# A change to a kernel

A Trainium2 kernel in raw Bass. Each change is traced through the code before it is run; then its result is given, and at the end why.

## The inputs

The reference program's inputs, by name, type and shape:

~~~text
x: float32 [8, 256, 128]
ctx_1024: float32 [8, 512, 128]
mask_SxS2_bk1: bool [256, 512]
L0_attn_Wq: float32 [128, 128]
L0_attn_bq: float32 [128]
L0_attn_Wk: float32 [128, 128]
L0_attn_bk: float32 [128]
L0_attn_Wv: float32 [128, 128]
L0_attn_bv: float32 [128]
L0_attn_Wo: float32 [128, 128]
L0_attn_bo: float32 [128]
L0_xattn_q_w: float32 [128, 128]
L0_xattn_q_b: float32 [128]
L0_xattn_k_w: float32 [128, 128]
L0_xattn_k_b: float32 [128]
L0_xattn_v_w: float32 [128, 128]
L0_xattn_v_b: float32 [128]
L0_xattn_o_w: float32 [128, 128]
L0_xattn_o_b: float32 [128]
L0_ffn_Wg: float32 [128, 8]
L0_ffn_bg: float32 [8]
L0_ffn_We: float32 [8, 128, 128]
L0_ffn_be: float32 [8, 128]
L1_attn_w_in: float32 [384, 128]
L1_attn_b_in: float32 [384]
L1_attn_w_out: float32 [128, 128]
L1_attn_b_out: float32 [128]
L1_xattn_Wq: float32 [128, 128]
L1_xattn_Wk: float32 [128, 128]
L1_xattn_Wv: float32 [128, 128]
L1_xattn_Wo: float32 [128, 128]
L1_xattn_lambda_param: float32 []
L1_xattn_ln1_g: float32 [128]
L1_xattn_ln1_b: float32 [128]
L1_xattn_ln2_g: float32 [128]
L1_xattn_ln2_b: float32 [128]
L1_xattn_ffn_w1: float32 [128, 512]
L1_xattn_ffn_b1: float32 [512]
L1_xattn_ffn_w2: float32 [512, 128]
L1_xattn_ffn_b2: float32 [128]
L1_ffn_w_up: float32 [512, 128]
L1_ffn_w_down: float32 [128, 512]
~~~

## The kernel

This version passes the check below. Parts that the changes do not touch are left out, as marked.

~~~python
from contextlib import ExitStack
from dataclasses import dataclass, field
import numpy as np
import concourse.bass as bass
from concourse import mybir
F32 = mybir.dt.float32
BF16 = mybir.dt.bfloat16
U8 = mybir.dt.uint8
ALU = mybir.AluOpType
ACT = mybir.ActivationFunctionType
AX = mybir.AxisListType
P = 128
B, S, D, SK = 8, 256, 128, 512
TQ, TK = S // P, SK // P
NE, FF = 8, 512
FC = FF // P
PARTS = 3
Q_OF = (0, 0, 0, 1, 2, 1)
K_OF = (1, 2, 0, 0, 0, 1)
NPROD = len(Q_OF)
NEG_MAX = -1.0e30
NEG_EXP = -3.0e38
LN_EPS, DEN_EPS, RMS_EPS = 1e-5, 1e-6, 1e-8
VW = 32
ZROWS = 2
HEADS = (16, 16, 16, 8)
HD = tuple(D // h for h in HEADS)
KEYS = (S, SK, S, SK)
GROUPS = tuple(h // 4 for h in HEADS)
# ... lines 30 to 36 stand in the diff
WIDE_ROWS = 64 + HALF_ROWS
LANES, SLOTS, WIDES, OUTS, OB, QN, MROWS = 3, 3, 2, 3, 1, 3, 4
CHAIN_OF = ("to0", "to1", "to2", "to3", "end")
PHASE_OF = {"to0": 0, "to1": 1, "to2": 2, "to3": 3}
ENGINES = ("pe", "act", "dve", "pool", "sp")
SEEN = 0.15
MAX_PE, MAX_DVE = (0, 0.23, 0.22, 0.23), (0, 0.68, 0.72, 0.62)
EXP_PE, EXP_BY, AV_PE = (0.3, 0.46, 0.36, 0.3), (0.62, 0.6, 0.5, 0.6), (1.2, 1.0, 0.8, 1.0)
NM_POOL, TURN_PE, TURN_DVE, KEEP_ACT = 1.2, 0.22, 0.28, 0.58
# ... lines 46 to 52 stand in the diff
    return [("dve", "stats" + n, 0.8, before), ("pool", "root" + n, 1.6, ("stats" + n,)), ("act", "rows" + n, 0.8, ("root" + n,)),
            ("pe", "turned" + n, 0.28, ("rows" + n,)), ("act", "turned kept" + n, 0.35, ("turned" + n,))]
def take_steps(p):
    norm = norm_steps("", () if p == 0 else ("updated",) if p != 2 else ("expert 3 kept",))
# ... lines 57 to 70 left out
    last = ("spread 0", "spread 1") if not early else ("k spread 0", "k spread 1", "q spread 0", "q spread 1")
    return steps + [("sp", "stack", 2.4, last)]
# ... lines 73 to 78 left out
for _i in range(4):
# ... lines 80 to 110 left out
class Run:
# ... lines 112 to 114 left out
    old: object = None
    new: object = None
    before: dict = field(default_factory=dict)
    last: object = None
    at: dict = field(default_factory=dict)
    spread: float = 0.0
@dataclass(eq=False)
class Event:
    kind: str
    core: object = None
    g: int = 0
    i: int = 0
# ... lines 127 to 133 stand in the diff
    never = 1e9
    free = {e: 0.0 for e in ENGINES}
    order = {e: [] for e in ENGINES}
    runs = []
    lane_free = [0.0] * LANES
    todo = [("to0", b, 0.0, None) for b in range(B)]
    slot_free, wide_free, out_free, query_free = [0.0] * SLOTS, [0.0] * WIDES, [0.0] * OUTS, [0.0] * QN
    query_of, query_before = {}, {}
    query_run = [None] * QN
    stacked, max_cores, exp_cores = [], [], []
# ... lines 144 to 147 left out
    exp_made, av_done, keep_done = [], [], []
    slot_users, wide_users, out_users = [[] for _ in range(SLOTS)], [[] for _ in range(WIDES)], [[] for _ in range(OUTS)]
    exp_queue, av_queue, keep_queue = [], [], []
    max_core = exp_core = None
    exp_next = 0
# ... lines 153 to 157 left out
    def chain_ready(run, step, t):
        _, name, _, needs = step
        last = run.last
# ... lines 161 to 181 left out
    while done < B:
        assert t < 3000, "the plan does not end"
        for l in range(LANES):
            if lane_free[l] <= t and (not by_lane[l] or FREES_LANE[by_lane[l][-1].name] in by_lane[l][-1].at):
                found = [c for c in todo if c[2] <= t]
                if found:
                    c = min(found, key=lambda c: c[1])
                    todo.remove(c)
                    name, b, _, old = c
# ... lines 191 to 200 left out
        if exp_core is None or exp_next == EXP_UNITS[exp_core.p] * GROUPS[exp_core.p]:
            found = [c for c in stacked if c not in exp_cores and (c.stacked if c.p == 0 else c.rows[0]) <= t]
            if found:
                exp_core = min(found, key=lambda c: (c.p > 0, max_cores.index(c) if c.p else c.b))
                exp_cores.append(exp_core)
                exp_next = 0
        for e in ENGINES:
# ... lines 208 to 219 left out
            if e == "pe":
                n = len(bank_used)
                bank = n < 2 or bank_used[n - 2] <= t
                if bank and turn_queue and turn_queue[0].core.nm[turn_queue[0].g] <= t:
                    found.append((RANK["turn"], 0, "turn", None, turn_queue[0]))
                elif bank and max_core and max_core.maxima < MAX_UNITS[max_core.p] * GROUPS[max_core.p]:
                    found.append((RANK["max"], 0, "max", None, None))
                u = len(exp_made)
                if exp_core and exp_next < EXP_UNITS[exp_core.p] * GROUPS[exp_core.p]:
                    g = exp_next // EXP_UNITS[exp_core.p]
                    if (u < 2 or exp_made[u - 2] <= t) and (exp_core.p == 0 or exp_core.rows[g] <= t):
# ... lines 231 to 238 stand in the diff
                if (x.core.p > 0) == (e == "act") and x.made <= t and (x.n < PROBS or (x.n - PROBS) // QUAD < len(av_done) and av_done[(x.n - PROBS) // QUAD] <= t):
                    found.append((RANK["exp"], 0, "exp", None, x))
            if e == "act" and keep_queue:
                k = keep_queue[0]
                if k.made <= t and (k.core.out >= 0 or min(out_free) <= t):
                    found.append((RANK["keep"], 0, "keep", None, k))
# ... lines 245 to 250 left out
            if e == "sp" and row_queue and row_queue[0].made <= t:
                found.append((RANK["row"], 0, "row", None, row_queue[0]))
# ... lines 253 to 255 left out
            if kind == "chain":
                _, name, us, _ = what
                at_step[e][run.lane] += 1
                order[e].append((t, Event(name, run=run)))
                end = t + us
# ... lines 261 to 307 left out
            elif kind == "max":
# ... lines 309 to 313 left out
                if ev.kind == "turn":
                    row = Event("row", ev.core, ev.g, 0, ev.n)
# ... lines 316 to 319 left out
            elif kind == "nm":
# ... lines 321 to 323 left out
                free[e] = t + NM_POOL
                ev.core.nm[ev.g] = t + NM_POOL + SEEN
            elif kind == "row":
                ev = row_queue.pop(0)
                order[e].append((t, ev))
                free[e] = t + ROW_SP * (1 if ev.core.p < 3 else 2)
                ev.core.rows[ev.g] = free[e] + ROW_LANDS
                row_landed.append(free[e] + ROW_LANDS)
            elif kind == "exp" and e == "pe":
                core, j, u = exp_core, exp_next, len(exp_made)
                ev = Event("exp", core, j // EXP_UNITS[core.p], j % EXP_UNITS[core.p], u)
                exp_next += 1
                exp_made.append(never)
                order[e].append((t, ev))
                free[e] = t + EXP_PE[core.p]
                ev.made = free[e] + SEEN
                exp_queue.append(ev)
                if exp_next == EXP_UNITS[core.p] * GROUPS[core.p] - EARLY:
                    todo.append((CHAIN_OF[core.p + 1], core.b, t, core))
# ... lines 343 to 352 stand in the diff
                order[e].append((t, ev))
                free[e] = t + EXP_BY[ev.core.p]
                exp_made[ev.n] = free[e] + SEEN
            elif kind == "av":
                ev = av_queue.pop(0)
                order[e].append((t, ev))
# ... lines 359 to 371 stand in the diff
                    ev.core.out = take(out_free)
                    out_users[ev.core.out].append(ev.core)
# ... lines 374 to 381 stand in the diff
        for run in lane:
            run.before = dict(seen)
            seen[run.name] += 1
    return order, runs, exp_cores, query_of, query_before, slot_users, wide_users, out_users
ORDER, RUNS, EXP_CORES, QUERY_OF, QUERY_BEFORE, SLOT_USERS, WIDE_USERS, OUT_USERS = plan()
MADE_BY, MADE = [], []
for _, _e in ORDER["pe"]:
# ... lines 389 to 400 stand in the diff
MROW_DMAS = (0, 2, 2, 4)
MROW_TO = [16 * sum(MROW_DMAS[e.core.p] for e in TURNS[n % MROWS:n + 1:MROWS]) for n in range(len(TURNS))]
STACK_DMAS = (4, 4, 4, 5)
SLOT_BEFORE, WIDE_BEFORE, OUT_BEFORE, STACK_TO = {}, {}, {}, {}
for _before, _users in ((SLOT_BEFORE, SLOT_USERS), (WIDE_BEFORE, WIDE_USERS), (OUT_BEFORE, OUT_USERS)):
    for _cores in _users:
        for _i, _c in enumerate(_cores):
            _before[_c] = _cores[_i - 1] if _i else None
for _cores in SLOT_USERS:
    for _i, _c in enumerate(_cores):
        STACK_TO[_c] = 16 * sum(STACK_DMAS[c.p] for c in _cores[:_i + 1])
OLD_RUN = {r.old: r for r in RUNS if r.old}
def run_before(run, names):
    run = run.last
    while run and run.name not in names:
        run = run.last
    return run
def counted(**per):
    return lambda run: sum(n * run.before[name] for name, n in per.items())
# ... lines 420 to 451 left out
def weave(lanes):
    at = [next(lane, None) for lane in lanes]
    while any(t is not None for t in at):
        i = min((t, i) for i, t in enumerate(at) if t is not None)[1]
        at[i] = next(lanes[i], None)
# ... lines 457 to 463 left out
        if e.run not in begun:
# ... lines 465 to 469 left out
def decoder(nc, x, ctxT, maskq, maskk, weights, columns, rows_in, experts_bias, out):
    with ExitStack() as ctx:
# ... lines 472 to 479 left out
        def sbs(n, name, shape, dt=F32):
            return [sb(f"{name}{i}", shape, dt) for i in range(n)]
# ... lines 482 to 485 left out
        ident = sb("ident", [P, P])
# ... lines 487 to 489 left out
        first = sb("first", [P, NE, NE])
# ... lines 491 to 495 left out
        keep = sb("keep", [P, 1])
# ... lines 497 to 500 left out
        X = sbs(B, "X", [P, TQ, D])
        QP = sbs(SLOTS, "QP", [P, 16, S], BF16)
        QW = sbs(WIDES, "QW", [P, 8, S], BF16)
        KS = sbs(SLOTS, "KS", [P, 8, SK], BF16)
        V = sbs(SLOTS, "V", [P, TK, 16, VW])
        KV = sbs(SLOTS, "KV", [P, 16, VW])
        qf = sbs(SLOTS, "qf", [P, P])
        mx = sbs(SLOTS, "mx", [P, TQ, 16])
# ... lines 509 to 515 stand in the diff
        scratch = sbs(LANES, "scratch", [P, PARTS * (S + SK)], BF16)
        hn = sbs(LANES, "hn", [P, TQ, D])
        hT = sbs(LANES, "hT", [P, S])
        An = sbs(LANES, "An", [P, TQ, D])
        stats = sbs(LANES, "stats", [P, TQ, 6])
        mv = sbs(LANES, "mv", [P, TQ, 2])
        rstd = sbs(LANES, "rstd", [P, TQ])
        nshift = sbs(LANES, "nshift", [P, TQ])
        rms = sbs(LANES, "rms", [P, TQ])
        ssum = sbs(LANES, "ssum", [P, TQ])
        rden = sbs(LANES, "rden", [P, TQ * 16])
        gl = sbs(LANES, "gl", [P, TQ, NE])
        gm = sbs(LANES, "gm", [P, TQ])
        gsum = sbs(LANES, "gsum", [P, TQ])
        grec = sbs(LANES, "grec", [P, TQ])
        gp = sbs(LANES, "gp", [P, TQ, NE])
        rank = sbs(LANES, "rank", [P, TQ, NE])
        gate = sbs(LANES, "gate", [P, TQ, NE])
# ... lines 534 to 546 left out
        bounce = [nc.dram_tensor(f"bounce{l}", (NPROD + ZROWS, P, S + SK), BF16, kind="Internal").ap() for l in range(LANES)]
        mb = psum("mb", [P, 2, 512])
        eb = psum("eb", [P, 2, 512])
        ob = psum("ob", [P, OB, 512])
        side = psum("side", [P, LANES, 512])
# ... lines 552 to 555 left out
        slot_init, values_init = sem("slot_init"), sem("values_init")
        dve_step, pool_step = sem("dve_step"), sem("pool_step")
        max_scores, max_used, nm_ready = sem("max_scores"), sem("max_used"), sem("nm_ready")
        exp_scores, av_done, out_kept = sem("exp_scores"), sem("av_done"), sem("out_kept")
# ... lines 560 to 569 left out
        an_ready, at_ready = sems(LANES, "an_ready", "at_ready")
        gexp_in, gexp_out, gate_ready, gateT_ready, experts_used = sems(LANES, "gexp_in", "gexp_out", "gate_ready", "gateT_ready", "experts_used")
        ffn_kept, acc_biased, sq_ready, rms_sum, rms_root = sems(LANES, "ffn_kept", "acc_biased", "sq_ready", "rms_sum", "rms_root")
        def w(name, lo=0, n=None):
            a, b = W_COLS[name]
            return W[:, a + lo:(a + lo + n) if n else b]
        def row(name):
            return rows[:, R_COLS[name][0]:R_COLS[name][1]]
        def c(name, i=0):
            return col[:, C_COLS[name] + i:C_COLS[name] + i + 1]
        def q_of(core, h, n=1):
            return QW[core.wide][0:WIDE_ROWS, h:h + n] if core.p == 3 else QP[core.slot][:, h:h + n]
# ... lines 582 to 588 stand in the diff
            old = SLOT_BEFORE[run.new]
            if old:
                eng.wait_ge(av_done, UNITS_TO[old])
        class Chain:
# ... lines 593 to 599 left out
            def link(self, ins, plain=False):
                self.done(ins)
                self.wait()
                if plain:
                    wait_alone(self.eng)
# ... lines 605 to 608 left out
        def _(sp):
# ... lines 610 to 616 left out
            sp.dma_start(rows[:], rows_in.to_broadcast([P, R_TOTAL])).then_inc(const_in, 16)
# ... lines 618 to 630 left out
            def spread(l, part, of, lo, n):
                at = [i for i in range(NPROD) if of[i] == part]
                every = at[1] - at[0] if len(at) > 1 else 1
                dst = bounce[l][at[0]:at[-1] + 1:every].rearrange("c p t -> p c t")[:, :, lo:lo + n]
                sp.dma_start(dst, parts[l][:, part, lo:lo + n].unsqueeze(1).to_broadcast([P, len(at), n])).then_inc(bounce_in[l], 16)
# ... lines 636 to 643 left out
            def chain_steps(run):
# ... lines 645 to 651 left out
                n, slot = KEYS[p], core.slot
                if p in (1, 3):
                    yield "ctx load"
                    last = run_before(run, ("to1", "to3"))
                    if last:
                        sp.wait_ge(lane_free[l], N_RUNS(last) + 1)
# ... lines 658 to 662 left out
                last = run_before(run, ("to0", "to1", "to2", "to3"))
                if last:
                    sp.wait_ge(stack_in[last.new.slot], STACK_TO[last.new])
# ... lines 666 to 681 left out
                sp.wait_ge(slot_init, slot + 1)
                slot_emptied(sp, run)
                if p == 3 and WIDE_BEFORE[core]:
                    sp.wait_ge(av_done, UNITS_TO[WIDE_BEFORE[core]])
                back = bounce[l].rearrange("c (d h) t -> (c d) h t", h=HEADS[p])
                for r in range(2):
                    if p == 3:
                        sp.dma_start(QW[core.wide][64 * r:64 * r + HALF_ROWS], back[HALF_ROWS * r:HALF_ROWS * (r + 1), :, 0:S]).then_inc(stack_in[slot], 16)
                        sp.dma_start(KS[slot][64 * r:64 * r + HALF_ROWS, :, 0:SK], back[HALF_ROWS * r:HALF_ROWS * (r + 1), :, S:S + n]).then_inc(stack_in[slot], 16)
                    else:
                        sp.dma_start(QP[slot][64 * r:64 * r + 64, r::2, :], back[0:64, r::2, 0:S]).then_inc(stack_in[slot], 16)
                        sp.dma_start(KS[slot][64 * r:64 * r + HALF_ROWS, :, 0:n], back[0:HALF_ROWS, r::2, S:S + n]).then_inc(stack_in[slot], 16)
                if p == 3:
                    sp.dma_start(QW[core.wide][HALF_ROWS:64], back[NPROD * 16:NPROD * 16 + 16, :, 0:S]).then_inc(stack_in[slot], 16)
            def row_of_maxima(e):
# ... lines 697 to 700 left out
                sp.wait_ge(stack_in[core.slot], STACK_TO[core])
                if core.p == 3:
                    for j in range(4):
                        at = HALF_ROWS + 2 * PARTS * (j % 2)
                        sp.dma_start(QW[core.wide][at:at + PARTS, 4 * g + j, :], row_[PARTS * j:PARTS * (j + 1), :]).then_inc(mrow_in[ring], 16)
                else:
                    for r in range(2):
                        at = 64 * r + HALF_ROWS
                        sp.dma_start(QP[core.slot][at:at + MAX_ROWS, 4 * g + r:4 * g + 4:2, :],
                                     row_[:].unsqueeze(1).to_broadcast([MAX_ROWS, 2, S])).then_inc(mrow_in[ring], 16)
# ... lines 711 to 713 left out
        def _(pool):
            chain = Chain(pool, pool_step)
            link, done = chain.link, chain.done
            G = nc.gpsimd
# ... lines 718 to 740 left out
            G.memset(ssum[0][:], 0.0).then_inc(pool_const, 2)
# ... lines 742 to 749 left out
            def shift(run):
                l = run.lane
                link(G.tensor_scalar(nshift[l][:], mv[l][:, :, 0], -1.0, None, ALU.mult))
                G.tensor_tensor(nshift[l][:], nshift[l][:], rstd[l][:], ALU.mult).then_inc(ln_shift[l], 1)
            def split_keys(run, n):
# ... lines 755 to 757 left out
                G.tensor_copy(parts[l][:, 1, S:S + n], xs[l][:, S:S + n]).then_inc(k_part[l], 1)
                pool.wait_ge(k_part[l], parts_before + 2)
                G.tensor_tensor(parts[l][:, 2, S:S + n], xs[l][:, S:S + n], parts[l][:, 1, S:S + n], ALU.subtract).then_inc(k_part[l], 1)
            def take(run, p, k):
# ... lines 762 to 765 left out
                if p == 0:
                    yield "qf"
                    pool.wait_ge(xs_ready[l], N_TO0(run) + 1)
                    G.tensor_copy(qf[run.new.slot][:], xs[l][:, P:2 * P]).then_inc(qf_ready[l], 1)
# ... lines 770 to 775 left out
            def bias(run, p):
# ... lines 777 to 781 left out
                G.tensor_tensor(X[b][:], X[b][:], row(f"o{p}").unsqueeze(1).to_broadcast([P, TQ, D]), ALU.add).then_inc(x_biased[b], 1)
            def chain_steps(run):
# ... lines 784 to 799 left out
                else:
                    yield "biased"
                    pool.wait_ge(x_updated[b], 4)
                    G.tensor_tensor(X[b][:], X[b][:], row("ln2_b").unsqueeze(1).to_broadcast([P, TQ, D]), ALU.add).then_inc(x_biased[b], 1)
# ... lines 804 to 807 left out
                    G.tensor_tensor(An[l][:], qn_of[b][:], row("ffn2").unsqueeze(1).to_broadcast([P, TQ, D]), ALU.add).then_inc(acc_biased[l], 1)
# ... lines 809 to 814 left out
                    link(G.tensor_tensor(rms[l][:], rms[l][:], constant[:, 3, :], ALU.add))
                    link(power(rms[l][:], rms[l][:], 2))
                    link(G.tensor_tensor(rstd[l][:], rms[l][:], rstd[l][:], ALU.mult))
# ... lines 818 to 821 left out
                    link(G.tensor_tensor(rms[l][:], rms[l][:], constant[:, 3, :], ALU.add))
                    power(rms[l][:], rms[l][:], 2).then_inc(rms_root[l], 1)
            def minus_maxima(e):
                slot, g = e.core.slot, e.g
                pool.wait_ge(max_used, e.n + 3)
                m = mx[slot][:, :, 4 * g:4 * g + 4]
                r = nmr[slot][:, :, 4 * g:4 * g + 4]
                n = [nm[slot][:, :, 4 * g:4 * g + 4, a] for a in range(PARTS)]
                done(G.tensor_scalar(n[0], m, -1.0, None, ALU.mult))
                link(G.tensor_scalar(r, m, -1.0, None, ALU.mult))
                link(G.tensor_tensor(r, r, n[0], ALU.subtract))
                link(G.tensor_copy(n[1], r))
                G.tensor_tensor(n[2], r, n[1], ALU.subtract).then_inc(nm_ready, 1)
            def values():
# ... lines 836 to 842 stand in the diff
            pe.wait_ge(pool_const, 2)
            def turn(run, k, src):
                l = run.lane
                pe.wait_ge(ln_rows[l], N_TURNS(run) + k)
                for t in range(TQ):
                    ins = nc.tensor.transpose(side[:, l, t * P:(t + 1) * P], src[:, t, :], ident[:])
                ins.then_inc(filled[l], 1)
            def take(run, p, k):
                l = run.lane
                bank = side[:, l, :]
                yield "turned"
                turn(run, k, qn_of[run.b] if p == 3 else hn[l])
# ... lines 855 to 863 left out
                for t in range(KEYS[p] // P):
                    ins = nc.tensor.matmul(bank[:, t * D:(t + 1) * D], src[:, t * P:(t + 1) * P], w(f"v{p}"), start=True, stop=True)
                ins.then_inc(filled[l], 1)
                if p == 0:
                    yield "keys"
                    pe.wait_ge(xs_ready[l], N_TO0(run) + 1)
                    nc.tensor.transpose(bank[:, 0:P], xs[l][:, S:S + P], ident[:]).then_inc(filled[l], 1)
                    yield "kv"
                    pe.wait_ge(kTM_ready[l], N_TO0(run) + 1)
                    nc.tensor.matmul(bank, kTM[l], V[run.new.slot][:, 0, :, :].rearrange("p h e -> p (h e)"), start=True, stop=True).then_inc(filled[l], 1)
# ... lines 874 to 890 stand in the diff
                for t in range(TQ):
                    ins = nc.tensor.transpose(bank[:, t * P:(t + 1) * P], An[l][:, t, :], ident[:])
                ins.then_inc(filled[l], 1)
                yield "projected"
                pe.wait_ge(at_ready[l], N_FINISH(run) + 1)
                for t in range(TQ):
                    ins = nc.tensor.matmul(bank[:, S + t * D:S + (t + 1) * D], AT[l][:, t * P:(t + 1) * P], w(f"o{p}"), start=True, stop=True)
                ins.then_inc(filled[l], 1)
            def experts(run):
                l, n = run.lane, N_TO2(run)
                bank = side[:, l, :]
                yield "turned 1"
                turn(run, 1, hn[l])
# ... lines 904 to 939 left out
            def chain_steps(run):
# ... lines 941 to 945 left out
                if name in ("to1", "to3"):
                    yield "ctx"
                    pe.wait_ge(ctx_in[l], 16 * (N_CTX(run) + 1))
                    nc.tensor.matmul(side[:, l, :], w(f"k{PHASE_OF[name]}"), cT[l][:], start=True, stop=True).then_inc(filled[l], 1)
# ... lines 950 to 984 left out
            def turn_maxima(e):
# ... lines 986 to 988 left out
                dst = mb[:, e.n % 2, :].bitcast(BF16)
# ... lines 990 to 993 left out
            def scores_for_maxima(e):
# ... lines 995 to 997 left out
                if g == 0 and i == 0:
                    pe.wait_ge(stack_in[core.slot], STACK_TO[core])
# ... lines 1000 to 1007 left out
            def scores(e):
                core, g, i, u = e.core, e.g, e.i, e.n
                p = core.p
                if g == 0 and i == 0:
                    pe.wait_ge(stack_in[core.slot], STACK_TO[core])
# ... lines 1013 to 1018 left out
                kt = i // 2
# ... lines 1020 to 1024 left out
                elif p == 2:
                    n = (S, P)[kt]
                    part = bank[:, 0:2 * n].rearrange("p (j q) -> p j q", j=2)
                    nc.tensor.matmul(part, identb[:], wink_add[:].rearrange("p a q -> p (a q)")[:, 0:n].unsqueeze(1).to_broadcast([P, 2, n]),
                                     start=True, stop=False, skip_group_check=True)
                    ins = nc.tensor.matmul(part, k_of(core, h, kt * P, P), q_of(core, h, 2)[:, :, S - n:S], start=False, stop=True, skip_group_check=True)
                elif p == 1:
                    part = bank.rearrange("p (j q) -> p j q", j=2)
                    nc.tensor.matmul(part, identb[:], maskk_add[:, kt:kt + 1, :].to_broadcast([P, 2, S]), start=True, stop=False, skip_group_check=True)
                    ins = nc.tensor.matmul(part, k_of(core, h, kt * P, P), q_of(core, h, 2), start=False, stop=True, skip_group_check=True)
                else:
                    for j in range(2):
                        ins = nc.tensor.matmul(bank[:, j * S:(j + 1) * S], k_of(core, h + j, kt * P, P), q_of(core, h + j)[:, 0, :], start=True, stop=True)
# ... lines 1038 to 1065 stand in the diff
                if e.g == 0:
                    pe.wait_ge(lane_free[core.run.lane], N_RUNS(core.run) + 1)
                pe.wait_ge(probs_by[MADE_BY[u + QUAD - 1]], MADE[u + QUAD - 1])
                for j in range(QUAD):
                    g, i = divmod(QUAD * e.g + j, EXP_UNITS[core.p])
# ... lines 1071 to 1077 left out
            program("pe", {"max": scores_for_maxima, "turn": turn_maxima, "exp": scores, "av": value_sums}, chain_steps, prelude())
        @block.scalar
        def _(act):
            act.wait_ge(const_in, 2 * 16)
            act.wait_ge(pool_const, 2)
            nc.scalar.activation(keep[:], row("lambda"), ACT.Exp, scale=1.0).then_inc(act_const, 1)
            def turned(run, what):
                l = run.lane
                act.wait_ge(filled[l], fill(run, what))
                nc.scalar.copy(hT[l][:], side[:, l, 0:S]).then_inc(hT_ready[l], 1)
# ... lines 1088 to 1096 left out
            def take(run, p, k):
# ... lines 1098 to 1100 left out
                if p == 3:
                    last = QUERY_BEFORE[run.b]
                    if last:
                        act.wait_ge(lane_free[last.lane], N_RUNS(last) + 1)
# ... lines 1105 to 1121 left out
                nc.scalar.copy(parts[l][:, 0, 0:S], xs[l][:, 0:S]).then_inc(q_part[l], 1)
                if KEYS[p] == S:
                    nc.scalar.copy(parts[l][:, 0, S:2 * S], xs[l][:, S:2 * S]).then_inc(k_part[l], 1)
                if p == 0:
                    yield "keys kept"
                    act.wait_ge(filled[l], fill(run, "keys"))
                    nc.scalar.copy(kTM[l], bank[:, 0:P]).then_inc(kTM_ready[l], 1)
            def ctx_keys(run, p):
# ... lines 1130 to 1132 left out
                nc.scalar.activation(xs[l][:, S:S + SK], side[:, l, :], ACT.Identity, bias=c("zero") if p == 3 else c(f"k{p}")).then_inc(ctx_kept[l], 1)
                act.wait_ge(ctx_kept[l], N_CTX(run) + 1)
                nc.scalar.copy(parts[l][:, 0, S:S + SK], xs[l][:, S:S + SK]).then_inc(k_part[l], 1)
            def finish(run):
# ... lines 1137 to 1139 left out
                nc.scalar.copy(AT[l][:], side[:, l, 0:S]).then_inc(at_ready[l], 1)
            def chain_steps(run):
# ... lines 1142 to 1150 left out
                elif name == "to2":
# ... lines 1152 to 1164 left out
                    nc.scalar.copy(xs[l][0:NE, S:2 * S], bank[0:NE, 0:S]).then_inc(gateT_ready[l], 1)
                    yield from take(run, 2, 2)
                else:
# ... lines 1168 to 1184 left out
                    nc.scalar.copy(xs[l][:, 0:2 * S], bank).then_inc(ffn_kept[l], 1)
# ... lines 1186 to 1193 left out
            def exponentials(e):
                core, u = e.core, e.n
                act.wait_ge(exp_scores, u + 1)
                if u >= PROBS:
                    act.wait_ge(av_done, u - PROBS + 1)
                n = 2 * P if core.p == 2 and e.i >= 2 else FF
# ... lines 1200 to 1211 stand in the diff
                for i in range(2):
                    ins = nc.scalar.activation(wtmp[:, i, :], w(("up", "down")[i]), ACT.Abs, accum_out=absum[:, i:i + 1])
                ins.then_inc(act_const, 1)
                yield 24
                act.wait_ge(ternary_ready, 1)
            program("act", {"exp": exponentials, "keep": keep_outputs}, chain_steps, prelude())
        @block.vector
        def _(dve):
# ... lines 1220 to 1222 left out
            def prelude():
                yield 0
                dve.wait_ge(pool_const, 2)
                for i in range(SLOTS):
                    V_.tensor_copy(KS[i][:], own_max[:].unsqueeze(2).to_broadcast([P, 8, SK]))
# ... lines 1228 to 1230 left out
                link(V_.tensor_scalar(maskq_add[:], maskq8, NEG_MAX, None, ALU.mult))
                link(V_.tensor_scalar(maskk_add[:], maskk8, NEG_EXP, None, ALU.mult))
                V_.tensor_reduce(own[:], head_of.rearrange("p a h -> p h a"), AX.X, ALU.add).then_inc(masks_ready, 1)
# ... lines 1234 to 1244 left out
                for i, n in enumerate(("up", "down")):
# ... lines 1246 to 1249 left out
                    link(V_.tensor_tensor(w(n), w(n), wtmp[:, i, :], ALU.add))
                V_.memset(junk[:, 0, 2:3], 0.0).then_inc(ternary_ready, 1)
                for i in range(OB):
                    V_.memset(junk[:, 0, 3 + i:4 + i], 0.0).then_inc(out_kept, 1)
# ... lines 1254 to 1266 left out
                dve.wait_ge(q_part[l], before + 2)
                V_.tensor_tensor(parts[l][:, 2, 0:S], xs[l][:, 0:S], parts[l][:, 1, 0:S], ALU.subtract).then_inc(q_part[l], 1)
            def values(run, p):
                l, slot, heads, hd, tk = run.lane, run.new.slot, HEADS[p], HD[p], KEYS[p] // P
# ... lines 1271 to 1284 stand in the diff
                l, b, slot = run.lane, run.b, run.new.slot
                yield "stats"
                if p == 0:
                    dve.wait_ge(x_in[b], 16)
                stats_of(run, X[b])
                if p == 0:
# ... lines 1291 to 1296 left out
                    V_.scalar_tensor_tensor(xs[l][:, 0:2 * S], f32_scratch[l][:, 0:2 * S], 1.0, xs[l][:, 0:2 * S], ALU.min, ALU.add).then_inc(xs_ready[l], 1)
# ... lines 1298 to 1303 left out
                    V_.tensor_tensor(KV[slot][:], side[:, l, :].rearrange("p (h e) -> p h e", h=16),
                                     own[:].unsqueeze(2).to_broadcast([P, 16, VW]), ALU.mult).then_inc(lane_free[l], 1)
# ... lines 1306 to 1308 left out
                    yield "values"
                    values(run, p)
            def finish(run, p):
                l, b, heads, hd = run.lane, run.b, HEADS[p], HD[p]
# ... lines 1313 to 1330 stand in the diff
                if p < 3:
                    dve.wait_ge(x_biased[b], p + 1)
                    V_.tensor_tensor(X[b][:], X[b][:], y, ALU.add).then_inc(x_updated[b], 1)
                    dve.wait_ge(x_updated[b], (1, 2, 4)[p])
                else:
                    link(V_.tensor_tensor(An[l][:], qn_of[b][:], y, ALU.add))
            def norm_affine(run, k, src, centred, g, dst, b_):
# ... lines 1338 to 1341 left out
                for t in range(TQ):
                    ins = V_.scalar_tensor_tensor(centred[:, t, :], src[:, t, :], mv[l][:, t, 0:1], row(g), ALU.subtract, ALU.mult)
# ... lines 1344 to 1346 left out
                for t in range(TQ):
                    ins = V_.scalar_tensor_tensor(dst[:, t, :], centred[:, t, :], rstd[l][:, t:t + 1], b_(t), ALU.mult, ALU.add)
                normed.append(ins)
            normed = []
            def experts(run):
# ... lines 1352 to 1383 left out
                V_.tensor_tensor(gate[l][:], gate[l][:], grec[l][:].unsqueeze(2).to_broadcast([P, TQ, NE]), ALU.mult).then_inc(gate_ready[l], 1)
                yield "gate bias kept"
                dve.wait_ge(filled[l], fill(run, "gate bias"))
                acc = An[l]
                V_.tensor_tensor(acc[:], X[b][:], bank[:, 0:S].rearrange("p (t d) -> p t d", t=TQ), ALU.add).then_inc(experts_used[l], 1)
                dve.wait_ge(experts_used[l], n * 4 + 1)
                dve.wait_ge(gate_ready[l], n + 1)
                for i in range(4):
# ... lines 1392 to 1394 left out
                    for e in range(4):
                        last = half_ == 1 and e == 3
# ... lines 1397 to 1405 left out
            def chain_steps(run):
# ... lines 1407 to 1418 left out
                else:
# ... lines 1420 to 1434 left out
                    V_.tensor_scalar(ssum[l][:], bank[:, S:S + TQ], 1.0 / FF, None, ALU.mult).then_inc(rms_sum[l], 1)
# ... lines 1436 to 1440 left out
            def maxima(e):
                core, g, i = e.core, e.g, e.i
                slot = core.slot
# ... lines 1444 to 1464 left out
            def masked_products(e):
                u = e.n
                dve.wait_ge(exp_scores, u + 1)
                if u >= PROBS:
                    dve.wait_ge(av_done, u - PROBS + 1)
                V_.tensor_tensor(probs[:, u % PROBS, :].rearrange("p (j q) -> p j q", j=4), eb[:, u % 2, :].rearrange("p (j q) -> p j q", j=4),
                                 tri[:].unsqueeze(1).to_broadcast([P, 4, P]), ALU.mult).then_inc(probs_by[0], 1)
# ... lines 1472 to 1527 left out
~~~

## The check

Each version is built for the chip and then run in the instruction-level simulator with its race detector on. The run must end, and the outputs must be finite and agree with the reference within bounds. A version can fail by a data race, a semaphore race, a deadlock, NaN or inf, wrong values, a read of memory that it has not written, or a refusal by the build. The simulator fills memory that was never written with NaN and refuses most reads of bytes that still belong to an earlier tile.

## Change 1, to the kernel above

~~~diff
--- before.py
+++ after.py
@@ -30,7 +30,7 @@
 SCALE = (1.0, 8 ** -0.5, 8 ** -0.5, 16 ** -0.5)
 MAX_UNITS = (0, 8, 4, 8)
 EXP_UNITS = (2, 8, 4, 8)
-V_AT = (8, 8, 8, 0)
+V_AT = ((8, 17), (8, 17), (8, 17), (0,))
 PROBS, QUAD, AHEAD = 8, 4, 2
 MAX_ROWS = 4 * PARTS
 HALF_ROWS = NPROD * 8
@@ -46,7 +46,7 @@
 ROW_SP, ROW_LANDS, STACK_LANDS, SPREAD_LANDS, CTX_LANDS = 0.6, 2.2, 7.0, 3.0, 3.5
 EARLY, X_LANDS = 8, 9.0
 def finish_steps(p):
-    return [("pe", "outputs", (1.8, 1.8, 1.8, 1.0)[p], ()), ("pool", "biased", 0.75, ()),
+    return [("pe", "outputs", 0.65, ()), ("pool", "biased", 0.75, ()),
             ("dve", "scaled", 0.95, ("outputs",)), ("pe", "scaled turned", 0.28, ("scaled",)), ("act", "scaled kept", 0.3, ("scaled turned",)),
             ("pe", "projected", 0.5, ("scaled kept",)), ("dve", "updated", 0.45, ("projected", "biased"))]
 def norm_steps(n, before):
@@ -127,7 +127,7 @@
     n: int = 0
     run: object = None
     made: float = 0.0
-    pair: int = 0
+    turn: int = 0
     first: bool = False
     last: bool = False
 def plan():
@@ -231,8 +231,7 @@
                         found.append((RANK["exp"], 0, "exp", None, None))
                 if av_queue:
                     a = av_queue[0]
-                    pair = a.pair
-                    if exp_made[QUAD * a.n + QUAD - 1] <= t and (not a.first or pair < OB or (pair - OB < len(keep_done) and keep_done[pair - OB] <= t)):
+                    if exp_made[QUAD * a.n + QUAD - 1] <= t and (not a.first or a.turn < OB or (a.turn - OB < len(keep_done) and keep_done[a.turn - OB] <= t)):
                         found.append((RANK["av"], 0, "av", None, a))
             if e in ("act", "dve") and exp_queue:
                 x = exp_queue[0]
@@ -343,10 +342,9 @@
                 elif EXP_UNITS[core.p] * GROUPS[core.p] <= EARLY and exp_next == 1:
                     todo.append((CHAIN_OF[core.p + 1], core.b, t, core))
                 if u % QUAD == QUAD - 1:
-                    per = 2 * EXP_UNITS[core.p] // QUAD
                     a = Event("av", core, j // QUAD, 0, u // QUAD)
-                    a.first, a.last = a.g % per == 0, a.g % per == per - 1
-                    a.pair = sum(GROUPS[c.p] // 2 for c in exp_cores[:-1]) + a.g // per
+                    a.first, a.last = j == QUAD - 1, exp_next == EXP_UNITS[core.p] * GROUPS[core.p]
+                    a.turn = len(exp_cores) - 1
                     av_queue.append(a)
             elif kind == "exp":
                 ev = exp_queue.pop(0)
@@ -359,13 +357,12 @@
                 free[e] = t + AV_PE[ev.core.p]
                 av_done.append(free[e] + SEEN)
                 if ev.last:
-                    k = Event("keep", ev.core, ev.g // (2 * EXP_UNITS[ev.core.p] // QUAD), 0, ev.pair)
+                    k = Event("keep", ev.core, 0, 0, ev.turn)
                     k.made = free[e] + SEEN
                     keep_queue.append(k)
-                    if k.g == GROUPS[ev.core.p] // 2 - 1:
-                        slot_free[ev.core.slot] = free[e] + SEEN
-                        if ev.core.wide >= 0:
-                            wide_free[ev.core.wide] = free[e] + SEEN
+                    slot_free[ev.core.slot] = free[e] + SEEN
+                    if ev.core.wide >= 0:
+                        wide_free[ev.core.wide] = free[e] + SEEN
             elif kind == "keep":
                 ev = keep_queue.pop(0)
                 if ev.core.out < 0:
@@ -374,8 +371,7 @@
                 order[e].append((t, ev))
                 free[e] = t + KEEP_ACT
                 keep_done.append(free[e] + SEEN)
-                if ev.g == GROUPS[ev.core.p] // 2 - 1:
-                    ev.core.kept = free[e] + SEEN
+                ev.core.kept = free[e] + SEEN
         t += 0.05
     for lane in by_lane:
         seen = {n: 0 for n in CHAIN_OF}
@@ -389,12 +385,11 @@
     if _e.kind == "exp":
         MADE_BY.append(int(_e.core.p > 0))
         MADE.append(sum(b == MADE_BY[-1] for b in MADE_BY))
-UNITS_TO, PAIRS_TO = {}, {}
-_u = _pairs = 0
-for _c in EXP_CORES:
+UNITS_TO, PHASES_TO = {}, {}
+_u = 0
+for _i, _c in enumerate(EXP_CORES):
     _u += EXP_UNITS[_c.p] * GROUPS[_c.p]
-    _pairs += GROUPS[_c.p] // 2
-    UNITS_TO[_c], PAIRS_TO[_c] = _u, _pairs
+    UNITS_TO[_c], PHASES_TO[_c] = _u, _i + 1
 TURNS = [e for _, e in ORDER["pe"] if e.kind == "turn"]
 TURN_N = {(e.core, e.g): i for i, e in enumerate(TURNS)}
 NM_N = {(e.core, e.g): i for i, e in enumerate([e for _, e in ORDER["pool"] if e.kind == "nm"])}
@@ -509,7 +504,7 @@
         nmr = sbs(SLOTS, "nmr", [P, TQ, 16])
         nm = sbs(SLOTS, "nm", [P, TQ, 16, PARTS], BF16)
         mrow = sbs(MROWS, "mrow", [MAX_ROWS, S], BF16)
-        OT = sbs(OUTS, "OT", [P, 4, S])
+        OT = sbs(OUTS, "OT", [P, 2, S])
         qn = sbs(QN, "qn", [P, TQ, D])
         cT = sbs(LANES, "cT", [P, SK])
         xs = sbs(LANES, "xs", [P, FC * S])
@@ -582,7 +577,7 @@
         def k_of(core, h, lo, n):
             return KS[core.slot][0:WIDE_ROWS, h, lo:lo + n] if core.p == 3 else KS[core.slot][:, h // 2, lo:lo + n]
         def v_of(core, t, h):
-            return V[core.slot][:].rearrange("p t h e -> p (t h) e")[:, t * HEADS[core.p] + h, :]
+            return V[core.slot][:, t, h, :]
         def wait_alone(eng):
             eng.nop(nofuse=True)
         def slot_emptied(eng, run):
@@ -836,7 +831,9 @@
                 for i in range(SLOTS):
                     yield 0.5 + 5 * i
                     link(G.memset(V[i][:], 0.0))
-                    G.memset(V[i][:, :, :, 16:17], 1.0).then_inc(values_init, 1)
+                    for j, at in enumerate(V_AT[0]):
+                        ins = G.memset(V[i][:, :, 8 * j:8 * j + 8, at + 8:at + 9], 1.0)
+                    ins.then_inc(values_init, 1)
             program("pool", {"nm": minus_maxima}, chain_steps, values())
         @block.tensor
         def _(pe):
@@ -874,17 +871,13 @@
             def finish(run, p):
                 l, o = run.lane, run.old.out
                 bank = side[:, l, :]
-                n, heads = HD[p] + 1, HEADS[p]
                 yield "outputs"
-                pe.wait_ge(out_kept, OB + PAIRS_TO[run.old])
+                pe.wait_ge(out_kept, OB + PHASES_TO[run.old])
                 if run.name in ("to1", "to3"):
                     pe.wait_ge(ctx_kept[l], N_CTX(run) + 1)
-                chosen = ident[:].rearrange("p (h e) -> p h e", e=VW)[:, :, V_AT[p]:V_AT[p] + n]
                 for t in range(TQ):
-                    for g in range(GROUPS[p]):
-                        lo = (t * heads + 4 * g) * n
-                        ins = nc.tensor.matmul(bank[:, lo:lo + 4 * n].rearrange("p (h e) -> p h e", e=n), OT[o][:, g, t * P:(t + 1) * P], chosen,
-                                               start=True, stop=True)
+                    for half in range(2):
+                        ins = nc.tensor.transpose(bank[:, (2 * t + half) * P:(2 * t + half + 1) * P], OT[o][:, half, t * P:(t + 1) * P], ident[:])
                 ins.then_inc(filled[l], 1)
                 yield "scaled turned"
                 pe.wait_ge(an_ready[l], N_FINISH(run) + 1)
@@ -1038,28 +1031,29 @@
                 ins.then_inc(exp_scores, 1)
             def values(core, g, i, u):
                 p = core.p
-                pair = PAIRS_TO[core] - GROUPS[p] // 2 + g // 2
-                bank = ob[:, pair % OB, (g % 2) * S:(g % 2 + 1) * S]
+                turn_ = PHASES_TO[core] - 1
+                bank = ob[:, turn_ % OB, (g % 2) * S:(g % 2 + 1) * S]
+                first_, end = g == 0, g >= GROUPS[p] - 2
                 pr = probs[:, u % PROBS, :]
                 kt = i // 2
                 heads = (2 * (i % 2), 2 * (i % 2) + 1)
-                if g % 2 == 0 and i == 0:
-                    pe.wait_ge(out_kept, pair + 1)
+                if g == 0 and i == 0:
+                    pe.wait_ge(out_kept, turn_ + 1)
                 if p == 0:
                     for t in range(TQ):
                         for j in heads:
                             at = ((j % 2) * TQ + t) * P
                             nc.tensor.matmul(bank[32 * j:32 * j + 32, t * P:(t + 1) * P], v_of(core, t, 4 * g + j), pr[:, at:at + P],
-                                             start=True, stop=(t == 0), skip_group_check=True)
+                                             start=(first_ and t == 0), stop=(end and t == 0), skip_group_check=True)
                     for j in heads:
                         ins = nc.tensor.matmul(bank[32 * j:32 * j + 32, P:2 * P], KV[core.slot][:, 4 * g + j, :], qf[core.slot][:],
-                                               start=False, stop=True, skip_group_check=True)
+                                               start=False, stop=end, skip_group_check=True)
                 else:
                     n = (S, P)[kt] if p == 2 else S
                     last = 1 if p == 2 else TK - 1
                     for j in heads:
                         ins = nc.tensor.matmul(bank[32 * j:32 * j + 32, S - n:S], v_of(core, kt, 4 * g + j), pr[:, (j % 2) * n:(j % 2 + 1) * n],
-                                               start=(kt == 0), stop=(kt == last), skip_group_check=True)
+                                               start=(first_ and kt == 0), stop=(end and kt == last), skip_group_check=True)
                 ins.then_inc(av_done, 1)
             def value_sums(e):
                 core, u = e.core, QUAD * e.n
@@ -1200,12 +1194,11 @@
                 nc.scalar.activation(probs[:, u % PROBS, 0:n], eb[:, u % 2, 0:n], ACT.Exp, scale=SCALE[core.p]).then_inc(probs_by[1], 1)
             def keep_outputs(e):
                 core = e.core
-                units = UNITS_TO[core] - (GROUPS[core.p] // 2 - 1 - e.g) * 2 * EXP_UNITS[core.p]
-                act.wait_ge(av_done, units)
+                act.wait_ge(av_done, UNITS_TO[core])
                 last = OLD_RUN[OUT_BEFORE[core]] if OUT_BEFORE[core] else None
                 if last:
                     act.wait_ge(filled[last.lane], fill(last, "outputs"))
-                nc.scalar.copy(OT[core.out][:, 2 * e.g:2 * e.g + 2, :].rearrange("p g q -> p (g q)"), ob[:, e.n % OB, :]).then_inc(out_kept, 1)
+                nc.scalar.copy(OT[core.out][:].rearrange("p g q -> p (g q)"), ob[:, e.n % OB, :]).then_inc(out_kept, 1)
             def prelude():
                 yield 18.0
                 act.wait_ge(w_in[3], 16)
@@ -1271,14 +1264,15 @@
                 dve.wait_ge(filled[l], fill(run, "v"))
                 dve.wait_ge(values_init, slot + 1)
                 slot_emptied(dve, run)
-                vb = side[:, l, 0:tk * D].rearrange("p (m d) -> p m d", d=hd)
-                dst = V[slot][:].rearrange("p t h e -> p (t h) e")[:, 0:tk * heads, V_AT[p]:V_AT[p] + hd]
-                if p == 3:
-                    ins = V_.tensor_copy(dst, vb)
-                else:
-                    bias = row(f"v{p}").rearrange("p (h d) -> p h d", d=hd)
-                    for t in range(tk):
-                        ins = V_.tensor_tensor(dst[:, t * heads:(t + 1) * heads, :], vb[:, t * heads:(t + 1) * heads, :], bias, ALU.add)
+                vb = side[:, l, 0:tk * D].rearrange("p (t h d) -> p t h d", t=tk, d=hd)
+                for j, at in enumerate(V_AT[p]):
+                    h = slice(8 * j, 8 * j + 8)
+                    dst = V[slot][:, 0:tk, h, at:at + hd]
+                    if p == 3:
+                        ins = V_.tensor_copy(dst, vb)
+                    else:
+                        bias = row(f"v{p}").rearrange("p (h d) -> p h d", d=hd)[:, h, :]
+                        ins = V_.tensor_tensor(dst, vb[:, :, h, :], bias.unsqueeze(1).to_broadcast([P, tk, 8, hd]), ALU.add)
                 if p:
                     ins.then_inc(lane_free[l], 1)
             def take(run, p, k):
@@ -1313,18 +1307,24 @@
                 n = N_FINISH(run)
                 yield "scaled"
                 dve.wait_ge(filled[l], fill(run, "outputs"))
-                m = TQ * heads
-                o = side[:, l, 0:m * (hd + 1)].rearrange("p (m e) -> p m e", e=hd + 1)
-                r = rden[l][:, 0:m]
+                n = TQ * 8
+                o = side[:, l, :].rearrange("p (n e) -> p n e", e=VW)
+                a = An[l][:].rearrange("p t (h d) -> p t h d", d=hd)
+                r = rden[l][:].rearrange("p (j n) -> p j n", n=n)
+                for j, at in enumerate(V_AT[p]):
+                    if p == 0:
+                        ins = V_.tensor_scalar(r[:, j, :], o[:, :, at + hd], DEN_EPS, None, ALU.add)
+                    else:
+                        ins = V_.reciprocal(r[:, j, :], o[:, :, at + hd])
+                link(ins)
                 if p == 0:
-                    link(V_.tensor_scalar(r, o[:, :, hd], DEN_EPS, None, ALU.add))
                     link(V_.reciprocal(r, r))
-                else:
-                    link(V_.reciprocal(r, o[:, :, hd]))
-                if p == 3:
-                    link(V_.tensor_scalar(r, r, keep[:], None, ALU.mult))
-                V_.tensor_tensor(An[l][:].rearrange("p t (h d) -> p (t h) d", d=hd), o[:, :, 0:hd],
-                                 r.unsqueeze(2).to_broadcast([P, m, hd]), ALU.mult).then_inc(an_ready[l], 1)
+                elif p == 3:
+                    link(V_.tensor_scalar(r[:, 0, :], r[:, 0, :], keep[:], None, ALU.mult))
+                for j, at in enumerate(V_AT[p]):
+                    ins = V_.tensor_tensor(a[:, :, 8 * j:8 * j + 8, :], o[:, :, at:at + hd].rearrange("p (t h) d -> p t h d", t=TQ),
+                                           r[:, j, :].rearrange("p (t h) -> p t h", t=TQ).unsqueeze(3).to_broadcast([P, TQ, 8, hd]), ALU.mult)
+                ins.then_inc(an_ready[l], 1)
                 yield "updated"
                 dve.wait_ge(filled[l], fill(run, "projected"))
                 y = side[:, l, S:2 * S].rearrange("p (t d) -> p t d", t=TQ)
~~~

### Trace

1. The hunks in order.
 - `V_AT` becomes tuples: (8, 17) for phases 0 to 2, (0,) for phase 3.
 - `finish_steps`: the planned cost of "outputs" becomes 0.65.
 - `Event.pair` becomes `turn`; the plan's `av` gate, `first`, `last`, `keep`, `slot_free`, `wide_free` and `kept` go per core.
 - `PAIRS_TO` becomes `PHASES_TO`.
 - `OT` shrinks from [P, 4, S] to [P, 2, S].
 - `v_of` indexes V[slot][:, t, h, :].
 - Pool `values()`: ones at two columns, by head half.
 - PE `finish`: four transposes fill the side bank.
 - PE `values`: one `ob` turn per core, with `start` only in group 0.
 - ACT `keep_outputs`: one copy per core.
 - DVE `values`: a loop over head halves with 4-D operands.
 - DVE `finish`: the new `o`, `a` and `r` views.

2. The V layout. Pool zeroes V[i] under `link`, then sets heads 0-7 at column 16 (8+8) and heads 8-15 at column 25 (17+8). DVE writes heads 0-7 at 8..15 and heads 8-15 at 17..24. With hd=8, the denominators sit at at+hd = 16 and 25, which match. In phase 3, hd=16 and at=0: values go to 0..15 of heads 0-7, and the ones are at 16 for exactly those heads. `v_of` reads h = 4g+j in 0..7 there, so the ones are present for every t.

3. Does one phase leave bytes that corrupt another sharing the slot? Phase 3 writes columns 0..15 of heads 0-7. A later phase 0-2 rewrites 8..15, and 0..7 stay stale but finite. The two heads that share a row are h and h+8. Head h+8 must be zero at 8..16, and nothing writes it there. Head h must be zero at 17..25, and nothing writes it there either. Rows 0..7 carry rubbish, but `o[:, :, at:at + hd]` starts at 8. No contamination.

4. Accumulation in `ob`, phase 1. Group 0, i=0 has heads 0 and 1, kt=0, start=True on partitions 0-31 and 32-63. i=1 does the same for heads 2 and 3. Each quadrant gets one start per core. The Trainium skill's PSUM page states that such a start clears the written bits of the whole 2 KiB bank in the quadrants written. `ob` has one 512-column fp32 bank, so the bits of columns 256..511 are clear too. Group 1, kt=0 has start=False, finds clear bits and overwrites the previous core's data; kt=1..3 add. Group 2 adds onto columns 0..255 and group 3 onto 256..511. Starts in group 1 would have cleared group 0's bits, and `first_ = g == 0` prevents that. Heads 4g+j for g=0 and g=2 are j and 8+j, the pair from step 3.

5. Phase 0: t=0 has start=True in group 0. t=1 has start=False on columns 128..255, whose bits are clear, so it overwrites. The KV product then adds there. Groups 1 to 3 have no start. `KV` comes from V[:, 0, :, :] over all 16 heads times `own`, so its zero columns stay zero. Phase 2: kt=0 writes all 256 columns, kt=1 adds on 128..255. Phase 3 has two groups: g=0 starts, g=1 overwrites on cleared bits, and `end` is g >= 0. All 128 rows and 512 columns are written in every phase, because `v_of` has 32 columns. The later full copy therefore reads no unwritten PSUM.

6. The `out_kept` counts. DVE's prelude gives 1 (OB). Core 0 waits for turn_+1 = 1; core k waits for k+1, which is the initial 1 plus k copies. The last core, turn 31, waits for 32. `finish` waits for OB + PHASES_TO = 1 + (k+1), reached by copy k itself. Can ACT's increment stand in for DVE's first? The copy for turn 0 needs `av_done` at UNITS_TO, and PE increments that only after passing wait 1. Closed.

7. The keep. `act.wait_ge(av_done, UNITS_TO[core])` covers all units of the core: 8, 32, 16 or 16 by phase. The copy is [P, 512] to OT flattened 2*256 = 512. Reuse of OT waits for `fill(last, "outputs")`, whose increment is on the last transpose. PE matmuls complete in program order by the TensorE page, so the earlier three have read OT.

8. The plan. j is taken before the increment, so j=3 marks the first quad. `exp_next` equal to 8, 32, 16 or 16 marks the last; all are multiples of 4, so `last` lands on u % 4 == 3. `turn` is len(exp_cores)-1, and the new core was appended before its first exp. Could a wait cycle arise? The next core's `av` needs the previous keep, which needs an `OT` slot. The plan carries the same gates (`keep_done[a.turn - OB]`, `min(out_free) <= t`), and the engine orders come from its times. A plan that cannot end would trip its assert. A core of phases 0 to 2 now takes its OT slot only at its end, which is later than before, so pressure on that pool falls. Some chain conditions are left out; the printed part shows no cycle.

9. The transposes. (2t+half)*P reaches 384..511 at t=1, half=1, exactly one bank. Both sides are fp32 and `ident` is [P, P]. The bank was formerly filled only to 288 or 272 columns. Who could still read 288..511? In to1 and to3 the ctx result fills the bank, and PE waits on `ctx_kept`. For the other runs, `lane_free` is raised at the end of DVE `values`, at the KV product or, in an `end` run, at its last step; the start-of-run waits are left out. The old writes already crossed column 256, so the S:2S readers had to be ordered before them. Afterwards "scaled turned" waits on `an_ready`, after DVE has read `o`, and "projected" on `at_ready`, which follows it.

10. DVE `finish` indices. Column (2t+half)*128 + 32j + e gives n = 8t + 4*half + j = 8t + (h mod 8). So `(t h)` with t=2 and h=8 is right, and `a[:, :, 8j:8j+8]` puts each half at its own heads. `r` is [P, 2, 16] over the 32 columns of `rden`. Phase 3 touches only r[:, 0, :]. The first reciprocal or add of a two-half loop has no increment, and `link(ins)` covers the second. The Vector queue is strict FIFO, but the VectorE page warns that the DRAIN after every DVE op is no fence for a read-after-write. Here a semaphore wait on the later instruction stands between them, and `norm_affine` has the same shape. The earlier value of `n`, `N_FINISH(run)`, is not read later in the function.

11. DVE `values` operands. `vb` is [P, tk, heads, hd]; `dst` is [P, tk, 8, hd]; the bias broadcast is [P, tk, 8, 8]. That is three free dims, as in the old V memset. Each has one PSUM input and an SBUF output. Both halves write disjoint columns, and the increment is on the last for p > 0. In phase 0 neither is incremented; the old code also issued two such writes, followed by later DVE signals.

12. Pool ones. Two memsets, with only the second carrying `values_init`. Could DVE or PE pass before the first lands? The GPSIMD page warns that cores are not synchronised between instructions. But each core runs its own share in order, and an instruction completes only when all eight have finished with writes drained. The second's completion therefore implies the first's on the same partitions. The bytes are disjoint, and both follow the linked zeroing. How the race detector orders two Pool instructions is not printed; this is the remaining doubt.

13. Weighing. No certain fault was found. The riskiest new access is group 1 of each core written with start=False over the previous core's sums. It is closed by the start in group 0, which clears the bits of the whole bank per quadrant. Residual risks are the uncounted Pool memset and unseen plan conditions under the new timing. The forecast is a pass.

Verdict before the run: it passes the check (chance of passing: 82 in 100).

### Result

The version passed the check. It also gave the right result on a Trainium2 chip.

## Why change 1 passed

A near version produced NaN or inf:

~~~text
NonfiniteError: rden0 has 8192 nonfinite elements, 50%
~~~

From that version to this one:

~~~diff
--- before.py
+++ after.py
@@ -1034,5 +1034,5 @@
                 turn_ = PHASES_TO[core] - 1
                 bank = ob[:, turn_ % OB, (g % 2) * S:(g % 2 + 1) * S]
-                begin, end = g < 2, g >= GROUPS[p] - 2
+                first_, end = g == 0, g >= GROUPS[p] - 2
                 pr = probs[:, u % PROBS, :]
                 kt = i // 2
@@ -1045,5 +1045,5 @@
                             at = ((j % 2) * TQ + t) * P
                             nc.tensor.matmul(bank[32 * j:32 * j + 32, t * P:(t + 1) * P], v_of(core, t, 4 * g + j), pr[:, at:at + P],
-                                             start=begin, stop=(end and t == 0), skip_group_check=True)
+                                             start=(first_ and t == 0), stop=(end and t == 0), skip_group_check=True)
                     for j in heads:
                         ins = nc.tensor.matmul(bank[32 * j:32 * j + 32, P:2 * P], KV[core.slot][:, 4 * g + j, :], qf[core.slot][:],
@@ -1054,5 +1054,5 @@
                     for j in heads:
                         ins = nc.tensor.matmul(bank[32 * j:32 * j + 32, S - n:S], v_of(core, kt, 4 * g + j), pr[:, (j % 2) * n:(j % 2 + 1) * n],
-                                               start=(begin and kt == 0), stop=(end and kt == last), skip_group_check=True)
+                                               start=(first_ and kt == 0), stop=(end and kt == last), skip_group_check=True)
                 ins.then_inc(av_done, 1)
             def value_sums(e):
~~~

One core's `ob` bank collects all its groups. Groups 0 and 2 share columns 0..255 and groups 1 and 3 share 256..511. By the PSUM skill page, a start clears the written bits of the whole 2 KiB bank in the quadrants written, and a later matmul without a start overwrites where the bit is clear.

Here `first_, end = g == 0, g >= GROUPS[p] - 2`, with `start=(first_ and kt == 0)` or `start=(first_ and t == 0)`, gives each quadrant one start per core. Group 1 overwrites on clear bits, and groups 2 and 3 add.

The near version had `begin` as `g < 2`. In phases 1 and 2, group 1's start cleared group 0's bits, so group 2 replaced heads 0-3. V has zero at column 16 for heads 8-11, because their ones are at 25, so those denominators became 0 and `V_.reciprocal` gave inf in `rden0`. Phase 0 adds `DEN_EPS` first, so it would stay finite though wrong. Phase 3 has no group 2 to lose anything.

The 50% would fit the 16 values of `r[:, 0, :]`, of which 8 (heads 0-3, two `t`) are lost, if only that half is counted; of all 32 columns it would be 25%. The printed 8192 is not reconciled: 128 x 8 is 1024, and all of `rden0` holds 4096.

The trace in hindsight. Step 4 decided it: it counted one start per quadrant and core, and stated that starts in group 1 "would have cleared group 0's bits", which is the near version's fault. Step 5 did the same for phase 0, where `t == 0` matters too. Recounted: 8, 32, 16 and 16 units by phase, 32 turns, and old fills of 288 and 272 columns all hold.

Step 9 leaned on left-out start-of-run waits for the side bank. The pass shows no race there in the simulator. Step 12 left open how the detector treats the first of two Pool memsets, which has no increment; it raised nothing. The chip run gave the right result.

To carry over. When several accumulation groups are merged into one PSUM bank, count the starts per bank and quadrant over the bank's whole use. On trn2 a later start in another column range makes the next adding matmul overwrite the earlier sums.
